# A change to a kernel

A Trainium2 kernel in raw Bass. Each change is traced through the code before it is run; then its result is given, and at the end why.

## The kernel

This version passes the check below. Parts that the changes do not touch are left out, as marked.

~~~python
from contextlib import ExitStack
import numpy as np
import concourse.bass as bass
from concourse import mybir
F32 = mybir.dt.float32
BF16 = mybir.dt.bfloat16
ALU = mybir.AluOpType
ACT = mybir.ActivationFunctionType
AX = mybir.AxisListType
P = 128
TPB = 2
ROWS = 257
HEADS_A, DIM_A, FEAT = 16, 8, 64
GH = 8
HEADS, DH, WIN = 8, 64, 64
UH = 4
EPS_LN, EPS_A = 1e-5, 1e-6
MASKED = -2.0 ** 100
def rotary_tables(tokens):
    half = np.arange(0, DH, 2, dtype=np.float32)
    inv = (1.0 / np.power(np.float32(10000.0), half / np.float32(DH))).astype(np.float32)
# ... lines 22 to 24 left out
    base = (half + np.float32(0.4 * DH)) / np.float32(1.4 * DH)
# ... lines 26 to 28 left out
    sign = np.concatenate([-np.ones(DH // 2), np.ones(DH // 2)])[None, :]
    tabs = [np.cos(fr) * sc * 8.0, sign * np.sin(fr) * sc * 8.0, np.cos(fr) / sc, sign * np.sin(fr) / sc]
    out = np.stack(tabs).astype(np.float32)
    return np.ascontiguousarray(out.reshape(4, tokens // P, P, DH).transpose(2, 0, 1, 3).reshape(P, -1))
def window_masks():
# ... lines 34 to 36 left out
    before = np.where(i > j, MASKED, 0.0)
# ... lines 38 to 40 left out
    both = [np.concatenate([first, odd], 0), np.concatenate([even, odd], 0)]
    return np.ascontiguousarray(np.stack([np.tile(m, (1, UH)) for m in both], 1).astype(np.float32).reshape(P, -1))
# ... lines 43 to 51 left out
def build(nc, x, w_qkv, w_out, b_out, rf, wqkv, q_scale, k_scale, wo, ln_g, ln_b, w1, b1, w2, b2, out,
          upto=5):
    B, N, D = x.shape
    assert N == TPB * P and D == P
    L, _, QKV = wqkv.shape
    INNER = QKV // 3
# ... lines 58 to 67 left out
    with ExitStack() as ctx:
        def sb(name, shape, dt=F32):
            return ctx.enter_context(nc.sbuf_tensor(name, shape, dt))
        def sem(name):
            return ctx.enter_context(nc.semaphore(name))
        x1_d = nc.dram_tensor("x1_d", [B, N, D], F32, kind="Internal").ap()
        y_d = [nc.dram_tensor(f"y{n}_d", [B, ROWS, D], F32, kind="Internal").ap() for n in range(2 * L)]
        ident = sb("ident", [P, P])
        ident_b = sb("ident_b", [P, P], BF16)
        zrow = sb("zrow", [B, D])
        half_neg = sb("half_neg", [P, 16])
        tabs = sb("tabs", [P, 4, TPB, DH])
        masks_f = sb("masks_f", [P, TPB, UH * P])
        masks = sb("masks", [P, TPB, UH * P], BF16)
# ... lines 82 to 87 left out
        bout = sb("bout", [P, D])
        wqkv_s = sb("wqkv_s", [P, L, QKV])
        wo_s = sb("wo_s", [P, L, INNER // P, D])
        w1_s = sb("w1_s", [P, L, 2 * HID])
        w2_s = sb("w2_s", [P, L, HC, D])
        scales = sb("scales", [P, 2 * L, 2, DH])
        ltab = sb("ltab", [P, L, 4, TPB, DH])
        lngb = sb("lngb", [P, L, 2])
        b1_s = sb("b1_s", [P, L, 2, HC])
        b2_s = sb("b2_s", [P, L, D])
        pairs = [ctx.enter_context(nc.psum_tensor(f"banks{2 * n}", [P, 1024], F32)) for n in range(4)]
        psA = [pairs[n][:, :] for n in range(4)]
        bank = [pairs[n // 2][:, 512 * (n % 2):512 * (n % 2) + 512] for n in range(8)]
# ... lines 101 to 106 left out
        set_done = sem("set_done")
# ... lines 108 to 110 left out
        def load(eng, dst, src):
            eng.dma_start(dst, src).then_inc(w_in, 16)
            n_w[0] += 16
        def load_late(eng, dst, src):
            eng.dma_start(dst, src).then_inc(late_in, 16)
            n_late[0] += 16
        block = ctx.enter_context(nc.Block())
        def setup_sync(sp):
# ... lines 119 to 128 left out
            load(sp, bout[:, :], b_out.rearrange("(a d) -> a d", a=1).broadcast_to([P, D]))
        def late_loads(sp, part):
            if part == 0:
# ... lines 132 to 135 left out
                load_late(sp, wqkv_s[:], wqkv.rearrange("l p n -> p l n"))
# ... lines 137 to 139 left out
            if part % 2 == 1:
                load_late(sp, wo_s[:, l], wo[l].rearrange("(c p) d -> p c d", p=P))
# ... lines 142 to 147 left out
            else:
# ... lines 149 to 151 left out
                load_late(sp, b2_s[:, l, :], b2[l:l + 1, :].broadcast_to([P, D]))
                for s, src in enumerate((q_scale, k_scale)):
                    load_late(sp, scales[:, 2 * l + s, 0, :], src[l:l + 1, :].broadcast_to([P, DH]))
                    load_late(sp, scales[:, 2 * l + s, 1, 0:DH // 2],
                              src[l:l + 1, DH // 2:DH].broadcast_to([P, DH // 2]))
                    load_late(sp, scales[:, 2 * l + s, 1, DH // 2:DH],
                              src[l:l + 1, 0:DH // 2].broadcast_to([P, DH // 2]))
        def setup_gpsimd(pool):
            nc.gpsimd.memset(ident[:], 0.0).then_inc(set_c, 1)
            pool.wait_ge(set_c, 1)
            nc.gpsimd.affine_select(out=ident[:], in_=ident[:], compare_op=ALU.not_equal, fill=1.0, base=0,
                                    pattern=[[-1, P]], channel_multiplier=1).then_inc(set_c, 1)
            nc.gpsimd.memset(half_neg[:], -0.5).then_inc(set_c, 1)
        def setup_vector(dve):
            nc.vector.memset(zrow[:], 0.0)
# ... lines 167 to 174 stand in the diff
            nc.vector.tensor_scalar(rfa[:], rfb[:], FEAT ** -0.5, None, ALU.mult)
# ... lines 176 to 182 stand in the diff
            nc.vector.tensor_copy(masks[:], masks_f[:]).then_inc(set_done, 1)
            for l in range(L):
                for a in range(4):
                    s = scales[:, 2 * l + a // 2, a % 2, :].unsqueeze(1).broadcast_to([P, TPB, DH])
                    nc.vector.tensor_tensor(ltab[:, l, a], tabs[:, a], s, ALU.mult).then_inc(set_done, 1)
        def late_done(eng):
            eng.wait_ge(set_done, N_LATE)
            eng.wait_ge(late_in, n_late[0])
# ... lines 191 to 195 left out
        def setup_done(eng):
            eng.wait_ge(set_done, N_SET)
            eng.wait_ge(set_c, 3)
            eng.wait_ge(w_in, n_w[0])
# ... lines 200 to 204 left out
        xa = sa("xa", [P, 2, TPB, D])
# ... lines 206 to 209 left out
        a_xn = sa("a_xn", [P, TPB, D])
# ... lines 211 to 219 left out
        a_y = sa("a_y", [P, TPB, D])
        xr = sa("xr", [P, 2, TPB, D])
        a_y2 = sa("a_y2", [P, TPB, D])
# ... lines 223 to 227 left out
        a_x1 = sa("a_x1", [P, 2, TPB, D])
        a_yo = sa("a_yo", [P, 2, TPB, D])
        A = {k: sem("A_" + k) for k in (
            "x_in0", "x_in1", "st", "mv", "ve", "rs", "xn", "xT_ps", "xT", "qk_ps", "v_ps", "sq", "v", "ss_ps",
            "ss", "nrm", "kf_ps", "kf", "qf_ps", "qf", "kv_ps", "kv", "o_ps", "rd", "o", "oT_ps", "oT", "w_ps",
            "y", "xr_in0", "xr_in1", "kvT_ps", "kvT", "rs_xn", "mv2", "mv3", "st2", "ve2", "rs2", "yn", "x1", "st3", "ve3", "rs3", "yo", "out0", "out1")}
        only_a.close()
        FT = 2 * TPB
        f_h = sb("f_h", [P, 2, FT, D])
        f_y = sb("f_y", [P, 2, FT, D])
        f_x1 = sb("f_x1", [P, 2, FT, D])
# ... lines 239 to 242 left out
        f_xn = sb("f_xn", [P, FT, D])
# ... lines 244 to 246 left out
        f_yb = sb("f_yb", [P, 2, FT, D])
        f_yn = sb("f_yn", [P, 2, FT, D])
# ... lines 249 to 252 left out
        f_ln = sb("f_ln", [P, FT, D])
        f_o = sb("f_o", [P, 2, FT, D])
        hs = sb("hs", [P, 2, TPB, D])
        yt = sb("yt", [P, 2, TPB, D])
        hT = sb("hT", [P, TPB, P])
        qraw = sb("qraw", [P, TPB, INNER])
        sq = sb("sq", [P, 2 * INNER])
        ss = sb("ss", [P, 2 * TPB, 2 * HEADS])
        rr = sb("rr", [P, 2 * TPB, 2 * HEADS])
        m1k = sb("m1k", [P, INNER])
        m2k = sb("m2k", [P, INNER])
        ka = sb("ka", [P, INNER])
        m1q = sb("m1q", [P, INNER])
        m2q = sb("m2q", [P, INNER])
        qrot = sb("qrot", [P, TPB, INNER])
# ... lines 268 to 287 stand in the diff
        def until(eng, s, v):
            if isinstance(v, int) and v <= 0:
                return
            eng.wait_ge(s, v)
        def apart(eng):
            eng.sem_inc(passed, 1)
        def inv_std(pool, ve, rs, mv, stats_ready, v, ve_sem, rs_sem):
            until(pool, stats_ready, v)
            apart(pool)
            nc.gpsimd.tensor_scalar(ve, mv, EPS_LN, None, ALU.add).then_inc(ve_sem, 1)
            pool.wait_ge(ve_sem, v)
            nc.gpsimd.tensor_tensor(rs, ve, half_neg[:, 0:ve.shape[-1]], ALU.pow).then_inc(rs_sem, 1)
        def stats(dve, src, st, mv, tiles, st_sem, v, mv_sem):
# ... lines 301 to 303 left out
            apart(dve)
# ... lines 305 to 307 left out
        def normal(dst, src, mv, rs, t):
            return nc.vector.tensor_scalar(dst[:, t, :], src[:, t, :], mv[:, t, 0:1], rs[:, t:t + 1],
                                           ALU.subtract, ALU.mult)
        class Stages:
            def __init__(self, i):
                def held(d):
                    return not isinstance(i, int) or 0 <= i - d < B
                self.load, self.pre, self.ahead = held(-3), held(-2), held(-1)
                self.now, self.behind, self.tail, self.last = held(0), held(1), held(2), held(3)
        def steps(eng, step, between=None):
            parts = {0: 0, 1: 1, 2: 2, B - 1: 3, B: 4}
            def one(i, odd=True):
                step(i, Stages(i), odd=odd)
                if between and isinstance(i, int) and i in parts:
# ... lines 322 to 324 left out
            with eng.Fori(5, B - 4, 2) as i:
                one(i)
                one(i + 1, odd=False)
            for i in range(B - 3, B + 3):
                one(i)
        def par_of(i, odd):
            return i % 2 if isinstance(i, int) else int(odd)
        def a_sync(sp, i, on, odd=True):
# ... lines 333 to 352 left out
        def a_pool(pool, i, on, odd=True):
            p = par_of(i, odd)
            k = i - 2
            if on.tail:
                inv_std(pool, a_ve2[:], a_rs2[:], a_mv2[:, :, 1], A["mv2"], k + 1, A["ve2"], A["rs2"])
                pool.wait_ge(A["yn"], k + 1)
                pool.wait_ge(A[f"xr_in{p}"], 16 * half_count(k))
                until(pool, A[f"out{p}"], 32 * (half_count(k) - 1))
                nc.gpsimd.tensor_tensor(a_x1[:, p], a_y2[:], xr[:, p], ALU.add).then_inc(A["x1"], 1)
            if on.pre:
                inv_std(pool, a_ve[:], a_rs[:], a_mv[:, :, 1], A["mv"], i + 3, A["ve"], A["rs"])
            if on.tail:
                inv_std(pool, a_ve3[:], a_rs3[:], a_mv3[:, :, 1], A["mv3"], k + 1, A["ve3"], A["rs3"])
        def a_act(act, i, on, odd=True):
            p = par_of(i, odd)
            n = i - 1
            if on.now:
                act.wait_ge(A["qk_ps"], i + 1)
                nc.scalar.activation(a_sq[:], bank[4][:], ACT.Square)
                nc.scalar.copy(qkT[:, p].rearrange("p a n -> p (a n)"), bank[4][:]).then_inc(A["sq"], 1)
            if on.behind:
                act.wait_ge(A["qf_ps"], n + 1)
                until(act, A["o_ps"], n)
                for g in range(2):
                    nc.scalar.activation(qf[:, 4 * g:4 * g + 4].rearrange("p j n -> p (j n)"), psA[g], ACT.Exp
                                         ).then_inc(A["qf"], 1)
            if on.now:
# ... lines 380 to 382 left out
                act.wait_ge(A["v_ps"], i + 1)
                until(act, A["kvT_ps"], i - 1)
                for t in range(TPB):
                    e = nc.scalar.copy(vaug[:, p, t, :, 0, :],
                                       bank[7][:, N + t * P:N + (t + 1) * P].rearrange("p (j e) -> p j e", e=16))
                e.then_inc(A["v"], 1)
            if on.ahead:
                act.wait_ge(A["xT_ps"], i + 2)
                nc.scalar.copy(a_xT[:], bank[6][:, 0:N]).then_inc(A["xT"], 1)
            if on.now:
# ... lines 393 to 395 left out
                for g in range(2):
                    nc.scalar.activation(kf[:, :, 512 * g:512 * g + 512].rearrange("p t (c n) -> p c t n", c=2),
                                         psA[g].rearrange("p (c t n) -> p c t n", c=2, t=TPB), ACT.Exp
                                         ).then_inc(A["kf"], 1)
        def a_pe(pe, i, on, odd=True):
# ... lines 401 to 418 left out
            if on.now:
                pe.wait_ge(A["sq"], i + 1)
                nc.tensor.matmul(bank[4][:], hones[:], a_sq[:], start=True, stop=True).then_inc(A["ss_ps"], 1)
            if on.tail:
# ... lines 423 to 426 left out
                m.then_inc(A["w_ps"], 1)
# ... lines 428 to 439 left out
            if on.now:
# ... lines 441 to 445 left out
                m.then_inc(A["v_ps"], 1)
# ... lines 447 to 468 left out
            if on.behind:
# ... lines 470 to 480 left out
                m.then_inc(A["o_ps"], 1)
        def a_dve(dve, i, on, odd=True):
# ... lines 483 to 485 left out
            if on.tail:
                dve.wait_ge(A["o_ps"], k + 1)
                nc.vector.tensor_scalar(a_rd[:], bank[7][:, N:2 * N], EPS_A, None, ALU.add).then_inc(A["rd"], 1)
                dve.wait_ge(A["rd"], 2 * k + 1)
                nc.vector.reciprocal(a_rr[:], a_rd[:]).then_inc(A["rd"], 1)
                dve.wait_ge(A["rd"], 2 * k + 2)
                until(dve, A["w_ps"], k)
                nc.vector.tensor_tensor(a_oT[:], bank[7][:, 0:N], a_rr[:], ALU.mult).then_inc(A["o"], 1)
# ... lines 494 to 502 left out
            if on.last:
                l = i - 3
                dve.wait_ge(A["rs3"], l + 1)
                until(dve, A[f"out{1 - p}"], 32 * (half_count(l) - 1))
# ... lines 507 to 509 left out
            if on.tail:
                dve.wait_ge(A["w_ps"], k + 1)
                nc.vector.tensor_tensor(a_y[:], bank[7][:, 0:N].rearrange("p (t d) -> p t d", d=D),
                                        bout[:].unsqueeze(1).broadcast_to([P, TPB, D]), ALU.add).then_inc(A["y"], 1)
                dve.wait_ge(A["y"], k + 1)
                stats(dve, a_y, a_st2, a_mv2, TPB, A["st2"], 2 * (k + 1), A["mv2"])
            if on.behind:
# ... lines 517 to 520 left out
                until(dve, A["o_ps"], n)
# ... lines 522 to 528 left out
            if on.tail:
# ... lines 530 to 533 left out
                j.then_inc(A["yn"], 1)
            if on.pre:
                dve.wait_ge(A[f"x_in{p}"], 16 * half_count(i + 2))
                until(dve, A["rs"], i + 2)
                stats(dve, xa[:, p], a_st, a_mv, TPB, A["st"], 2 * (i + 3), A["mv"])
            if on.tail:
                dve.wait_ge(A["x1"], k + 1)
                stats(dve, a_x1[:, p], a_st3, a_mv3, TPB, A["st3"], 2 * (k + 1), A["mv3"])
        def half_count(n):
            return n // 2 + 1
# ... lines 544 to 549 stand in the diff
                self.n = l * B + self.b
                self.x = 2 * self.n + self.t
                self.l = l
# ... lines 553 to 564 stand in the diff
                until(sp, T["hT_ps"], 2 * n - 2)
                for c, row in ((0, 1), (1, 0)):
                    sp.dma_start(hs[:, q, :, 64 * c:64 * c + 64],
                                 y_d[2 * l][bass.ds(b, 1), row:row + N, 64 * c:64 * c + 64].rearrange(
                                     "b (t p) d -> p (b t) d", p=P)).then_inc(T[f"h_in{q}"], 16)
            def load_y(b, q):
                until(sp, T["yn"], 2 * (l * B + b) - 2)
                sp.dma_start(yt[:, q], y_d[2 * l][bass.ds(b, 1), 1:ROWS, :].rearrange(
                    "b (t p) d -> p (b t) d", p=P)).then_inc(T[f"y_in{q}"], 16)
            def store(b, q):
                sp.wait_ge(T["yn"], 2 * (l * B + b) + 2)
                sp.dma_start(y_d[2 * l + 1][bass.ds(b, 1), 1:ROWS, :].rearrange("b (t p) d -> p (b t) d", p=P),
                             yn[:, q]).then_inc(T[f"out{q}"], 16)
            def early_values(X):
# ... lines 579 to 597 stand in the diff
                    return
                r = 2 * X.p + X.t
                pool.wait_ge(T["ss"], X.x + 1)
# ... lines 601 to 640 stand in the diff
                act.wait_ge(T["nb"], X.x + 1)
                until(act, T[("pe_ps", "po_ps")[e]], X.x)
                for j in range(UH):
# ... lines 644 to 717 stand in the diff
                dve.wait_ge(T["rr"], X.x + 1)
                dve.wait_ge(T["ka"], X.x + 1)
                until(dve, T["kT_ps"], X.x - 1)
                nc.vector.tensor_tensor(krot[:, X.t, :].rearrange("p (h d) -> p h d", d=DH),
# ... lines 722 to 867 stand in the diff
                for c in range(UH):
                    for w in range(2):
                        for e in range(2):
                            r = 64 * e
                            own = kT[r:r + 64, X.p, c, 1 - X.t, :]
                            q = qT[r:r + 64, X.t, c, 64 * w:64 * w + 64]
                            o = bank[e][64 * w:64 * w + 64, c * P:(c + 1) * P]
                            if w == 1:
                                m = nc.tensor.matmul(o, q, own, start=False, stop=True, skip_group_check=True)
                                if c == UH - 1 and e == 1:
                                    m.then_inc(T["s_ps"], 1)
                            elif X.t == 0:
                                nc.tensor.matmul(o[:, 0:64], q, own[:, 0:64], start=False, stop=True,
                                                 skip_group_check=True)
# ... lines 882 to 900 stand in the diff
            with eng.Fori(4, B - 2, 2) as i:
                step(i, 0)
                step(i + 1, 1)
            for i in range(B - 2, B + 2):
                step(i, i % 2)
        def halves(eng, l, slot):
            def step(i, p):
                for s in range(2):
                    slot(eng, l, i, p, s)
            return step
        M = B // 2
        A_BANK = (4, 5, 1)
        FIRST, REST = range(2), range(2, HC)
        def f_sync(sp, l, i, odd=False, load_next=True):
# ... lines 915 to 917 left out
            if not isinstance(m, int):
                apart(sp)
            until(sp, G["yb"], 1 * (m - 1))
            if not isinstance(m, int):
                apart(sp)
# ... lines 923 to 931 left out
            if l == L - 1 and isinstance(i, int) and i < 2:
# ... lines 933 to 939 left out
        def f_in_count(l, i):
            return 96 * (M // 2 * l) + 96 * half_count(i)
        def f_store(sp, l, i, odd=False):
            p = par_of(i, odd)
            m = l * M + i
            src, ready = (f_o, "o") if l == L - 1 else (f_yn, "yn")
# ... lines 946 to 954 left out
            if l == L - 1 and not (isinstance(i, int) and i + 2 >= M):
                f_x1_in(sp, i + 2, odd)
        def f_pool(pool, l, i, odd=False):
            p = par_of(i, odd)
            m = l * M + i
            inv_std(pool, f_ve[:], f_rs[:], f_mv[:, :, 1], G["mv"], m + 1, G["ve"], G["rs"])
        def f_pool_bias(pool, l, i, odd=False):
            p = par_of(i, odd)
            m = l * M + i
            until(pool, G["yn"], m - 1)
            nc.gpsimd.tensor_tensor(f_yb[:, p], f_y[:, p], b2_s[:, l, :].unsqueeze(1).broadcast_to([P, FT, D]),
                                    ALU.add).then_inc(G["yb"], 1)
        def f_pool_end(pool, l, i, odd=False):
            if l == L - 1:
# ... lines 969 to 971 left out
                pool.wait_ge(G[f"x1_in{p}"], 32 * half_count(i))
                until(pool, G[f"out{p}"], 32 * (M // 2 * l) + 32 * (half_count(i) - 1))
                nc.gpsimd.tensor_tensor(f_o[:, p], f_ln[:], f_x1[:, p], ALU.add).then_inc(G["o"], 1)
# ... lines 975 to 996 left out
        def f_dve_turned(dve, l, i, odd=False):
# ... lines 998 to 1001 left out
            nc.vector.tensor_scalar(f_hT[:, p, :], bank[0][:], lngb[:, l, 0:1], lngb[:, l, 1:2], ALU.mult, ALU.add
                                    ).then_inc(G["hT"], 1)
        def f_dve_gate(dve, l, i, chunks, odd=False):
            p = par_of(i, odd)
            m = l * M + i
            until(dve, G["w_ps"], m - 1)
            for c in chunks:
# ... lines 1009 to 1011 left out
                nc.vector.scalar_tensor_tensor(out=f_u[0:w, p, c, :], in0=bank[A_BANK[c]][0:w, :],
                                               scalar=b1_s[0:w, l, 0, c:c + 1], in1=f_g[0:w, c, :],
                                               op0=ALU.add, op1=ALU.mult).then_inc(G["u"], 1)
        def f_dve_out(dve, l, i, odd=False):
# ... lines 1016 to 1018 left out
            dve.wait_ge(G["w_ps"], m + 1)
            if l < L - 1:
                until(dve, G[f"out{p}"], 32 * (half_count(i) - 1) + 32 * (M // 2 * l))
            elif isinstance(i, int) and i < 2:
                until(dve, G[f"out{p}"], 32 * (M // 2 * l))
            nc.vector.tensor_tensor(f_yn[:, p].rearrange("p t d -> p (t d)"), f_yb[:, p].rearrange("p t d -> p (t d)"),
                                    bank[6 + p][:], ALU.add).then_inc(G["yn"], 1)
            if l == L - 1:
                dve.wait_ge(G["yn"], m + 1)
# ... lines 1028 to 1037 left out
        def f_pe_turn(pe, l, i, odd=False):
            m = l * M + i
            pe.wait_ge(G["xn"], m + 1)
            until(pe, G["hT"], m)
# ... lines 1042 to 1044 left out
        def f_pe_up(pe, l, i, chunks, odd=False):
            p = par_of(i, odd)
            m = l * M + i
            pe.wait_ge(G["hT"], m + 1)
# ... lines 1049 to 1057 left out
        def f_pe_down(pe, l, i, odd=False):
# ... lines 1059 to 1061 left out
            until(pe, G["yn"], m - 1)
# ... lines 1063 to 1066 left out
            j.then_inc(G["w_ps"], 1)
# ... lines 1068 to 1080 left out
        def phase(eng, k):
            eng.wait_ge(phase_end, k)
        @block.sync
        def _(sp):
            setup_sync(sp)
            steps(sp, lambda *a, **k: a_sync(sp, *a, **k), lambda part: late_loads(sp, part))
            for p in range(2):
                sp.wait_ge(A[f"out{p}"], 16 * B)
            sp.wait_ge(zero_out, 16 * 2 * L)
            sp.sem_inc(phase_end, 1)
            for l in range(L):
                phase(sp, 2 * l + 1)
                t_steps(sp, lambda i, p: t_sync(sp, l, i, p))
                for p in range(2):
                    sp.wait_ge(T[f"out{p}"], 8 * B * (l + 1))
# ... lines 1096 to 1170 left out
~~~

## The check

Each version is built for the chip and then run in the instruction-level simulator with its race detector on. The run must end, and the outputs must be finite and agree with the reference within bounds. A version can fail by a data race, a semaphore race, a deadlock, NaN or inf, wrong values, a read of memory that it has not written, or a refusal by the build. The simulator fills memory that was never written with NaN and refuses most reads of bytes that still belong to an earlier tile.

## Change 1, to the kernel above

~~~diff
--- before.py
+++ after.py
@@ -167,8 +167,6 @@
             nc.vector.memset(rfb[:], 0.0).then_inc(set_id, 1)
             nc.vector.memset(kvb[:], 0.0).then_inc(set_done, 1)
             nc.vector.memset(vaug[:], 1.0).then_inc(set_done, 1)
-            nc.vector.memset(vt[:], 1.0).then_inc(set_done, 1)
-            nc.vector.memset(ve[:], 1.0).then_inc(set_done, 1)
             dve.wait_ge(set_c, 2)
             nc.vector.tensor_copy(ident_b[:], ident[:]).then_inc(set_done, 1)
             dve.wait_ge(w_in, n_w[0])
@@ -176,7 +174,7 @@
             for c in range(4):
                 dve.wait_ge(set_ps, c + 1)
                 nc.vector.tensor_copy(wT[:, c, :], bank[c][:, 0:P]).then_inc(set_done, 1)
-        N_SET = 4 + 1 + 4
+        N_SET = 2 + 1 + 4
         N_LATE = N_SET + 1 + 4 * L
         def setup_late(dve):
             dve.wait_ge(late_in, n_late[0])
@@ -268,20 +266,21 @@
         krot = sb("krot", [P, TPB, INNER])
         qT = sb("qT", [P, TPB, 4, P])
         kT = sb("kT", [P, 2, 4, TPB, P])
-        vt = sb("vt", [P, 2, TPB, HEADS, DH + 1])
-        ve = sb("ve", [P, 2, HEADS, DH + 1])
+        vt = sb("vt", [P, 2, TPB, HEADS, DH])
+        ve = sb("ve", [P, 2, HEADS, DH])
         mx = sb("mx", [P, 2 * UH])
         nb = sb("nb", [P, TPB, 2 * UH])
         pr = sb("pr", [P, 2, UH, P])
         pT = sb("pT", [P, 2, UH, P])
+        ls = sb("ls", [P, 2, UH])
         rl = sb("rl", [P, 2, UH])
-        ot = sb("ot", [P, TPB, INNER])
         oT = sb("oT", [P, TPB, 4, P])
         yn = sb("yn", [P, 2, TPB, D])
         T = {k: sem("T_" + k) for k in (
             "h_in0", "h_in1", "y_in0", "y_in1", "ve0", "ve1", "hT_ps", "hT", "q_ps", "k_ps", "v_ps", "q", "qs", "ks", "v",
             "ss", "ssm", "rr", "qm", "qrot", "km", "ka", "krot", "qT_ps", "qT", "kT_ps", "kT", "s_ps", "mx", "nb",
-            "pe", "po", "pe_ps", "po_ps", "pTe", "pTo", "o_ps", "rl", "o", "oT_ps", "oT", "w_ps", "yn", "out0", "out1")}
+            "pe", "po", "le", "lo", "ne", "no", "pe_ps", "po_ps", "pTe", "pTo", "o_ps", "oT", "w_ps", "yn",
+            "out0", "out1")}
         G = {k: sem("F_" + k) for k in (
             "in0", "in1", "x1_in0", "x1_in1", "st", "mv", "ve", "rs", "xn", "hT_ps", "hT", "g_ps", "a_ps", "g", "u", "yb", "w_ps", "yn",
             "st2", "mv2", "ve2", "rs2", "ln", "o", "out0", "out1")}
@@ -544,6 +543,7 @@
         class Tile:
             def __init__(self, l, i, p, s, lag):
                 back, self.t = divmod(s - lag, 2)
+                self.end = 2 * B * (l + 1)
                 self.b = i + back
                 self.live = not isinstance(i, int) or 0 <= self.b < B
                 self.p = (p + back) % 2
@@ -553,12 +553,16 @@
         def swapped(on, src, dst, l, a, t):
             s4 = src.rearrange("p (h c d) -> p h c d", c=2, d=DH // 2)[:, :, ::-1, :]
             d4 = dst.rearrange("p (h c d) -> p h c d", c=2, d=DH // 2)
-            sin = ltab[:, l, a + 1, t, :].rearrange("p (c d) -> p c d", c=2).unsqueeze(1).broadcast_to([P, HEADS, 2, DH // 2])
+            sin = ltab[:, l, a + 1, t, :].rearrange("p (c d) -> p c d", c=2).unsqueeze(1).broadcast_to(
+                [P, HEADS, 2, DH // 2])
             return on.tensor_tensor(d4, s4, sin, ALU.mult)
         def straight(on, src, dst, l, a, t):
             cos = ltab[:, l, a, t, :].unsqueeze(1).broadcast_to([P, HEADS, DH])
             return on.tensor_tensor(dst.rearrange("p (h d) -> p h d", d=DH), src.rearrange("p (h d) -> p h d", d=DH),
                                     cos, ALU.mult)
+        def passed_tile(eng, s, X, d):
+            v = X.x + d + 1
+            until(eng, s, min(v, X.end) if isinstance(v, int) else v)
         def t_sync(sp, l, i, p):
             def load_h(b, q):
                 n = l * B + b
@@ -579,19 +583,20 @@
                 if not X.live:
                     return
                 sp.wait_ge(T["v"], X.x + 1)
-                until(sp, T["o_ps"], 4 * X.n - 4)
+                apart(sp)
+                until(sp, T["o_ps"], 2 * X.n - 2)
                 r = 64 * (1 - X.t)
                 sp.dma_start(ve[r:r + 64, X.p], vt[r:r + 64, X.p, X.t]).then_inc(T[f"ve{X.p}"], 16)
             def held(b):
                 return not isinstance(i, int) or 0 <= b < B
             if held(i + 1):
                 load_h(i + 1, 1 - p)
-            early_values(Tile(l, i, p, 0, 1))
+            early_values(Tile(l, i, p, 0, 2))
+            early_values(Tile(l, i, p, 1, 2))
             if held(i):
                 load_y(i, p)
             if held(i - 2):
                 store(i - 2, p)
-            early_values(Tile(l, i, p, 1, 1))
         def t_pool(pool, l, i, p, s):
             def power(X):
                 if not X.live:
@@ -601,40 +606,75 @@
                 apart(pool)
                 nc.gpsimd.tensor_scalar(ss[:, r, :], ss[:, r, :], 1e-24, None, ALU.max).then_inc(T["ssm"], 1)
                 pool.wait_ge(T["ssm"], X.x + 1)
-                until(pool, T["po"], X.x - 3)
+                until(pool, T["pe"], X.x - 3)
                 nc.gpsimd.tensor_tensor(rr[:, r, :], ss[:, r, :], half_neg[:], ALU.pow).then_inc(T["rr"], 1)
-            def rotate_q(X):
+            def turned_parts(X):
                 if not X.live:
                     return
                 pool.wait_ge(T["q"], X.x + 1)
                 until(pool, T["qrot"], X.x)
-                swapped(nc.gpsimd, qraw[:, X.t, :], m2q[:], l, 0, X.t)
-                straight(nc.gpsimd, qraw[:, X.t, :], m1q[:], l, 0, X.t).then_inc(T["qm"], 1)
+                straight(nc.gpsimd, qraw[:, X.t, :], m1q[:], l, 0, X.t)
+                swapped(nc.gpsimd, qraw[:, X.t, :], m2q[:], l, 0, X.t).then_inc(T["qm"], 1)
+            def add_q(X):
+                if not X.live:
+                    return
                 pool.wait_ge(T["qm"], X.x + 1)
                 until(pool, T["qT_ps"], X.x - 1)
                 nc.gpsimd.tensor_tensor(qrot[:, X.t, :], m1q[:], m2q[:], ALU.add).then_inc(T["qrot"], 1)
+            add_q(Tile(l, i, p, s, 1))
             power(Tile(l, i, p, s, 1))
-            rotate_q(Tile(l, i, p, s, 0))
+            turned_parts(Tile(l, i, p, s, 0))
+        def q_bank(X):
+            return bank[7 - X.t]
+        def k_bank(X):
+            return bank[6 + X.t]
+        def v_bank(X):
+            return bank[6 + X.t]
         def t_act(act, l, i, p, s):
+            def squares_k(X):
+                if not X.live:
+                    return
+                act.wait_ge(T["km"], X.x + 1)
+                until(act, T["ss"], X.x)
+                nc.scalar.activation(sq[:, INNER:], k_bank(X)[:], ACT.Square).then_inc(T["ks"], 1)
             def turned_h(X):
                 if not X.live:
                     return
                 act.wait_ge(T["hT_ps"], X.x + 1)
                 until(act, T["v_ps"], X.x - 1)
                 nc.scalar.copy(hT[:, X.t, :], bank[5][:, 0:P]).then_inc(T["hT"], 1)
-            def turned_o(X):
-                if not X.live:
-                    return
-                act.wait_ge(T["oT_ps"], X.x + 1)
+            def values(X):
+                if not X.live:
+                    return
+                act.wait_ge(T["v_ps"], X.x + 1)
+                until(act, T["o_ps"], X.x - 2)
+                nc.scalar.copy(vt[:, X.p, X.t].rearrange("p h d -> p (h d)"), v_bank(X)[:]).then_inc(T["v"], 1)
+            def weighed(X):
+                if not X.live:
+                    return
+                act.wait_ge(T["o_ps"], X.x + 1)
                 until(act, T["w_ps"], X.x - 1)
-                nc.scalar.copy(oT[:, X.t].rearrange("p j n -> p (j n)"), turn_bank(s, 0)[:]).then_inc(T["oT"], 1)
-            def values(X):
-                if not X.live:
-                    return
-                act.wait_ge(T["v_ps"], X.x + 1)
-                until(act, T["o_ps"], 2 * X.x - 4)
-                nc.scalar.copy(vt[:, X.p, X.t, :, 0:DH],
-                               project_bank(s, 0)[:].rearrange("p (h d) -> p h d", d=DH)).then_inc(T["v"], 1)
+                nc.scalar.copy(oT[:, X.t].rearrange("p j n -> p (j n)"), bank[4][:]).then_inc(T["oT"], 1)
+            def turned_odd(X):
+                if not X.live:
+                    return
+                act.wait_ge(T["po_ps"], X.x + 1)
+                until(act, T["o_ps"], X.x)
+                nc.scalar.copy(pT[:, 1].rearrange("p j n -> p (j n)"), bank[2][:]).then_inc(T["pTo"], 1)
+            def queries(X):
+                if not X.live:
+                    return
+                act.wait_ge(T["q_ps"], X.x + 1)
+                until(act, T["ss"], X.x)
+                nc.scalar.activation(sq[:, 0:INNER], q_bank(X)[:], ACT.Square).then_inc(T["qs"], 1)
+                until(act, T["qm"], X.x - 1)
+                nc.scalar.copy(qraw[:, X.t, :], q_bank(X)[:]).then_inc(T["q"], 1)
+            def turned_q(X):
+                if not X.live:
+                    return
+                act.wait_ge(T["qT_ps"], X.x + 1)
+                until(act, T["s_ps"], X.x - 1)
+                nc.scalar.copy(qT[:, X.t].rearrange("p j n -> p (j n)"), bank[3][:]).then_inc(T["qT"], 1)
             def exps(X, e):
                 if not X.live:
                     return
@@ -644,74 +684,77 @@
                     h = 2 * j + e
                     a = nc.scalar.activation(pr[:, e, j, :], bank[e][:, j * P:(j + 1) * P], ACT.Exp,
                                              bias=nb[:, X.t, UH * e + j:UH * e + j + 1],
-                                             scale=rr[:, 2 * X.p + X.t, h:h + 1])
+                                             scale=rr[:, 2 * X.p + X.t, h:h + 1], accum_out=ls[:, e, j:j + 1])
                 a.then_inc(T[("pe", "po")[e]], 1)
-            def queries(X):
-                if not X.live:
-                    return
-                act.wait_ge(T["q_ps"], X.x + 1)
-                until(act, T["qrot"], X.x - 1)
-                nc.scalar.copy(qraw[:, X.t, :], project_bank(s, 2)[:]).then_inc(T["q"], 1)
-            def turned_q(X):
-                if not X.live:
-                    return
-                act.wait_ge(T["qT_ps"], X.x + 1)
-                until(act, T["s_ps"], X.x - 1)
-                nc.scalar.copy(qT[:, X.t].rearrange("p j n -> p (j n)"), turn_bank(s, 2)[:]).then_inc(T["qT"], 1)
-            def turned_odd(X):
-                if not X.live:
-                    return
-                act.wait_ge(T["po_ps"], X.x + 1)
-                until(act, T["o_ps"], 2 * X.x)
-                nc.scalar.copy(pT[:, 1].rearrange("p j n -> p (j n)"), turn_bank(s, 3)[:]).then_inc(T["pTo"], 1)
             def turned_k(X):
                 if not X.live:
                     return
                 act.wait_ge(T["kT_ps"], X.x + 1)
                 until(act, T["s_ps"], X.x - 2)
-                nc.scalar.copy(kT[:, X.p, :, 1 - X.t, :], turn_bank(s, 4)[:].rearrange("p (j n) -> p j n", n=P)
+                nc.scalar.copy(kT[:, X.p, :, 1 - X.t, :], bank[3][:].rearrange("p (j n) -> p j n", n=P)
                                ).then_inc(T["kT"], 1)
-            def squares(X):
-                if not X.live:
-                    return
-                until(act, T["ss"], X.x)
-                nc.scalar.activation(sq[:, 0:INNER], project_bank(s, 2)[:], ACT.Square).then_inc(T["qs"], 1)
-                act.wait_ge(T["km"], X.x + 1)
-                nc.scalar.activation(sq[:, INNER:], project_bank(s, 1)[:], ACT.Square).then_inc(T["ks"], 1)
+            squares_k(Tile(l, i, p, s, 1))
             turned_h(Tile(l, i, p, s, 0))
-            turned_o(Tile(l, i, p, s, 3))
-            values(Tile(l, i, p, s, 1))
-            exps(Tile(l, i, p, s, 2), 0)
-            exps(Tile(l, i, p, s, 2), 1)
+            values(Tile(l, i, p, s, 2))
+            weighed(Tile(l, i, p, s, 4))
+            turned_odd(Tile(l, i, p, s, 3))
             queries(Tile(l, i, p, s, 0))
             turned_q(Tile(l, i, p, s, 1))
-            turned_odd(Tile(l, i, p, s, 2))
+            exps(Tile(l, i, p, s, 2), 1)
+            exps(Tile(l, i, p, s, 2), 0)
             turned_k(Tile(l, i, p, s, 1))
-            squares(Tile(l, i, p, s, 0))
         def t_dve(dve, l, i, p, s):
-            def rotate_k(X):
+            def share(X, e):
+                if not X.live:
+                    return
+                dve.wait_ge(T[("pe", "po")[e]], X.x + 1)
+                until(dve, T[("ne", "no")[e]], X.x)
+                nc.vector.reciprocal(rl[:, e], ls[:, e]).then_inc(T[("le", "lo")[e]], 1)
+                dve.wait_ge(T[("le", "lo")[e]], X.x + 1)
+                nc.vector.tensor_tensor(pr[:, e], pr[:, e], rl[:, e].unsqueeze(2).broadcast_to([P, UH, P]), ALU.mult
+                                        ).then_inc(T[("ne", "no")[e]], 1)
+            def sums(X):
+                if not X.live:
+                    return
+                dve.wait_ge(T["qs"], X.x + 1)
+                dve.wait_ge(T["ks"], X.x + 1)
+                until(dve, T["rr"], X.x - 3)
+                nc.vector.tensor_reduce(ss[:, 2 * X.p + X.t, :], sq[:].rearrange("p (h d) -> p h d", d=DH), AX.X,
+                                        ALU.add).then_inc(T["ss"], 1)
+            def peak(X):
+                if not X.live:
+                    return
+                dve.wait_ge(T["s_ps"], X.x + 1)
+                until(dve, T["nb"], X.x)
+                nc.vector.tensor_reduce(mx[:], psA[0].rearrange("p (j k) -> p j k", k=P), AX.X, ALU.max
+                                        ).then_inc(T["mx"], 1)
+            def add_k(X):
+                if not X.live:
+                    return
+                dve.wait_ge(T["km"], X.x + 1)
+                until(dve, T["krot"], X.x)
+                nc.vector.tensor_tensor(ka[:], m1k[:], m2k[:], ALU.add).then_inc(T["ka"], 1)
+            def minus_peak(X):
+                if not X.live:
+                    return
+                dve.wait_ge(T["mx"], X.x + 1)
+                until(dve, T["pe"], X.x - 1)
+                nc.vector.scalar_tensor_tensor(
+                    out=nb[:, X.t].rearrange("p (e j) -> p e j", e=2), in0=mx[:].rearrange("p (e j) -> p e j", e=2),
+                    scalar=-1.0, in1=rr[:, 2 * X.p + X.t, 0:HEADS].rearrange("p (j e) -> p e j", e=2),
+                    op0=ALU.mult, op1=ALU.mult).then_inc(T["nb"], 1)
+            def turned_even(X):
+                if not X.live:
+                    return
+                dve.wait_ge(T["pe_ps"], X.x + 1)
+                until(dve, T["o_ps"], X.x)
+                nc.vector.tensor_copy(pT[:, 0].rearrange("p j n -> p (j n)"), bank[2][:]).then_inc(T["pTe"], 1)
+            def swapped_k(X):
                 if not X.live:
                     return
                 dve.wait_ge(T["k_ps"], X.x + 1)
                 until(dve, T["ka"], X.x)
-                straight(nc.vector, project_bank(s, 1), m1k[:], l, 2, X.t)
-                swapped(nc.vector, project_bank(s, 1), m2k[:], l, 2, X.t).then_inc(T["km"], 1)
-            def residual(X):
-                if not X.live:
-                    return
-                if X.t == 0:
-                    dve.wait_ge(T[f"y_in{X.p}"], 16 * half_count(X.n))
-                    until(dve, T[f"out{X.p}"], 16 * (half_count(X.n) - 1))
-                dve.wait_ge(T["w_ps"], X.x + 1)
-                nc.vector.tensor_tensor(yn[:, X.p, X.t, :], yt[:, X.p, X.t, :], bank[4][:, 0:D], ALU.add
-                                        ).then_inc(T["yn"], 1)
-            def turned_even(X):
-                if not X.live:
-                    return
-                dve.wait_ge(T["pe_ps"], X.x + 1)
-                until(dve, T["o_ps"], 2 * X.x - 1)
-                nc.vector.tensor_copy(pT[:, 0].rearrange("p j n -> p (j n)"), turn_bank(s, 1)[:]
-                                      ).then_inc(T["pTe"], 1)
+                swapped(nc.vector, k_bank(X), m2k[:], l, 2, X.t)
             def norm_k(X):
                 if not X.live:
                     return
@@ -722,146 +765,58 @@
                                         ka[:].rearrange("p (h d) -> p h d", d=DH),
                                         rr[:, 2 * X.p + X.t, HEADS:].unsqueeze(2).broadcast_to([P, HEADS, DH]),
                                         ALU.mult).then_inc(T["krot"], 1)
-            def add_k(X):
-                if not X.live:
-                    return
-                dve.wait_ge(T["km"], X.x + 1)
-                until(dve, T["krot"], X.x)
-                nc.vector.tensor_tensor(ka[:], m1k[:], m2k[:], ALU.add).then_inc(T["ka"], 1)
-            def divide(X):
-                if not X.live:
-                    return
-                o = psA[2].rearrange("p (e n) -> p e n", e=2)[:, :, 0:UH * (DH + 1)].rearrange(
-                    "p e (j d) -> p e j d", d=DH + 1)
-                dve.wait_ge(T["o_ps"], 2 * X.x + 2)
-                until(dve, T["o"], X.x)
-                nc.vector.reciprocal(rl[:], o[:, :, :, DH]).then_inc(T["rl"], 1)
-                dve.wait_ge(T["rl"], X.x + 1)
-                until(dve, T["oT_ps"], X.x - 1)
-                nc.vector.tensor_tensor(ot[:, X.t].rearrange("p (j e d) -> p e j d", e=2, d=DH), o[:, :, :, 0:DH],
-                                        rl[:].unsqueeze(3).broadcast_to([P, 2, UH, DH]), ALU.mult
-                                        ).then_inc(T["o"], 1)
-            def sums(X):
-                if not X.live:
-                    return
-                dve.wait_ge(T["qs"], X.x + 1)
-                dve.wait_ge(T["ks"], X.x + 1)
-                until(dve, T["rr"], X.x - 3)
-                nc.vector.tensor_reduce(ss[:, 2 * X.p + X.t, :], sq[:].rearrange("p (h d) -> p h d", d=DH), AX.X,
-                                        ALU.add).then_inc(T["ss"], 1)
-            def peak(X):
-                if not X.live:
-                    return
-                dve.wait_ge(T["s_ps"], X.x + 1)
-                until(dve, T["nb"], X.x)
-                nc.vector.tensor_reduce(mx[:], psA[0].rearrange("p (j k) -> p j k", k=P), AX.X, ALU.max
-                                        ).then_inc(T["mx"], 1)
-                dve.wait_ge(T["mx"], X.x + 1)
-                until(dve, T["po"], X.x - 1)
-                nc.vector.scalar_tensor_tensor(
-                    out=nb[:, X.t].rearrange("p (e j) -> p e j", e=2), in0=mx[:].rearrange("p (e j) -> p e j", e=2),
-                    scalar=-1.0, in1=rr[:, 2 * X.p + X.t, 0:HEADS].rearrange("p (j e) -> p e j", e=2),
-                    op0=ALU.mult, op1=ALU.mult).then_inc(T["nb"], 1)
-            rotate_k(Tile(l, i, p, s, 0))
-            residual(Tile(l, i, p, s, 3))
-            turned_even(Tile(l, i, p, s, 2))
+            def residual(X):
+                if not X.live:
+                    return
+                if X.t == 0:
+                    dve.wait_ge(T[f"y_in{X.p}"], 16 * half_count(X.n))
+                    until(dve, T[f"out{X.p}"], 16 * (half_count(X.n) - 1))
+                dve.wait_ge(T["w_ps"], X.x + 1)
+                nc.vector.tensor_tensor(yn[:, X.p, X.t, :], yt[:, X.p, X.t, :], bank[5][:, 0:D], ALU.add
+                                        ).then_inc(T["yn"], 1)
+            def straight_k(X):
+                if not X.live:
+                    return
+                straight(nc.vector, k_bank(X), m1k[:], l, 2, X.t).then_inc(T["km"], 1)
+            share(Tile(l, i, p, s, 3), 0)
+            sums(Tile(l, i, p, s, 1))
+            peak(Tile(l, i, p, s, 2))
+            add_k(Tile(l, i, p, s, 1))
+            minus_peak(Tile(l, i, p, s, 2))
+            turned_even(Tile(l, i, p, s, 3))
+            swapped_k(Tile(l, i, p, s, 0))
             norm_k(Tile(l, i, p, s, 1))
-            add_k(Tile(l, i, p, s, 0))
-            divide(Tile(l, i, p, s, 2))
-            sums(Tile(l, i, p, s, 0))
-            peak(Tile(l, i, p, s, 1))
-        def turn_bank(s, k):
-            return bank[2 + (s + k) % 2]
-        def project_bank(s, k):
-            return bank[6 + (s + k) % 2]
+            share(Tile(l, i, p, s, 2), 1)
+            residual(Tile(l, i, p, s, 4))
+            straight_k(Tile(l, i, p, s, 0))
         def t_pe(pe, l, i, p, s):
             def turn(src, b, into):
                 for j in range(4):
                     m = nc.tensor.transpose(b[:, j * P:(j + 1) * P], src[:, j * P:(j + 1) * P], ident[:])
                 m.then_inc(into, 1)
-            def turn_o(X):
-                if not X.live:
-                    return
-                pe.wait_ge(T["o"], X.x + 1)
-                turn(ot[:, X.t], turn_bank(s, 0), T["oT_ps"])
+            def project_v(X):
+                if not X.live:
+                    return
+                passed_tile(pe, T["q"], X, 1)
+                nc.tensor.matmul(v_bank(X)[:], hT[:, X.t, :], wqkv_s[:, l, 2 * INNER:],
+                                 start=True, stop=True).then_inc(T["v_ps"], 1)
             def turn_h(X):
                 if not X.live:
                     return
                 pe.wait_ge(T[f"h_in{X.p}"], 32 * half_count(X.n))
-                until(pe, T["o"], X.x - 2)
+                until(pe, T["yn"], X.x - 4)
                 nc.tensor.transpose(bank[5][:, 0:P], hs[:, X.p, X.t, :], ident[:]).then_inc(T["hT_ps"], 1)
-            def project_v(X):
-                if not X.live:
-                    return
-                pe.wait_ge(T["ks"], X.x + 1)
-                nc.tensor.matmul(project_bank(s, 0)[:], hT[:, X.t, :], wqkv_s[:, l, 2 * INNER:],
-                                 start=True, stop=True).then_inc(T["v_ps"], 1)
-            def project_k(X):
-                if not X.live:
-                    return
-                pe.wait_ge(T["hT"], X.x + 1)
-                until(pe, T["qs"], X.x)
-                nc.tensor.matmul(project_bank(s, 1)[:], hT[:, X.t, :], wqkv_s[:, l, INNER:2 * INNER],
-                                 start=True, stop=True).then_inc(T["k_ps"], 1)
-            def out_project(X):
-                if not X.live:
-                    return
-                pe.wait_ge(T["oT"], X.x + 1)
-                for c in range(4):
-                    m = nc.tensor.matmul(bank[4][:, 0:D], oT[:, X.t, c, :], wo_s[:, l, c, :],
-                                         start=(c == 0), stop=(c == 3))
-                m.then_inc(T["w_ps"], 1)
-            def turn_even(X):
-                if not X.live:
-                    return
-                pe.wait_ge(T["pe"], X.x + 1)
-                turn(pr[:, 0].rearrange("p j n -> p (j n)"), turn_bank(s, 1), T["pe_ps"])
-            def project_q(X):
-                if not X.live:
-                    return
-                until(pe, T["v"], X.x)
-                nc.tensor.matmul(project_bank(s, 2)[:], hT[:, X.t, :], wqkv_s[:, l, 0:INNER],
-                                 start=True, stop=True).then_inc(T["q_ps"], 1)
-            def turn_q(X):
-                if not X.live:
-                    return
-                pe.wait_ge(T["qrot"], X.x + 1)
-                until(pe, T["oT"], X.x - 1)
-                turn(qrot[:, X.t], turn_bank(s, 2), T["qT_ps"])
             def turn_odd(X):
                 if not X.live:
                     return
-                pe.wait_ge(T["po"], X.x + 1)
-                pe.wait_ge(T["pTe"], X.x + 1)
-                turn(pr[:, 1].rearrange("p j n -> p (j n)"), turn_bank(s, 3), T["po_ps"])
-            def weigh(X, e):
-                if not X.live:
-                    return
-                pe.wait_ge(T[("pTe", "pTo")[e]], X.x + 1)
-                if e == 0:
-                    until(pe, T["yn"], X.x)
-                    if X.t == 1:
-                        pe.wait_ge(T[f"ve{X.p}"], 32 * half_count(X.n))
-                for j in range(UH):
-                    h = 2 * j + e
-                    o = bank[4 + e][:, j * (DH + 1):(j + 1) * (DH + 1)]
-                    early = vt[:, X.p, 0, h, :] if X.t == 0 else ve[:, X.p, h, :]
-                    nc.tensor.matmul(o[0:64], pT[:, e, j, 0:64], early, start=True, stop=True)
-                    m = nc.tensor.matmul(o[64:128], pT[:, e, j, 64:128], vt[:, X.p, X.t, h, :],
-                                         start=True, stop=True)
-                m.then_inc(T["o_ps"], 1)
-            def turn_k(X):
-                if not X.live:
-                    return
-                pe.wait_ge(T["krot"], X.x + 1)
-                pe.wait_ge(T["qT"], X.x + 1)
-                turn(krot[:, X.t], turn_bank(s, 4), T["kT_ps"])
+                pe.wait_ge(T["no"], X.x + 1)
+                until(pe, T["pTe"], X.x)
+                turn(pr[:, 1].rearrange("p j n -> p (j n)"), bank[2], T["po_ps"])
             def scores(X):
                 if not X.live:
                     return
                 pe.wait_ge(T["kT"], X.x + 1)
                 until(pe, T["pe"], X.x)
-                until(pe, T["po"], X.x)
                 for e in range(2):
                     nc.tensor.matmul(bank[e][:], ident_b[:], masks[:, X.t, :], start=True, stop=False,
                                      skip_group_check=True)
@@ -882,19 +837,75 @@
                             else:
                                 both = kT[r:r + 64, X.p, c, :, :].rearrange("p t (w k) -> p (t w) k", k=64)[:, 0:4:3, :]
                                 nc.tensor.matmul(o, q, both, start=False, stop=True, skip_group_check=True)
-            turn_o(Tile(l, i, p, s, 3))
+            def project_q(X):
+                if not X.live:
+                    return
+                pe.wait_ge(T["hT"], X.x + 1)
+                until(pe, T["ks"], X.x)
+                nc.tensor.matmul(q_bank(X)[:], hT[:, X.t, :], wqkv_s[:, l, 0:INNER],
+                                 start=True, stop=True).then_inc(T["q_ps"], 1)
+            def turn_q(X):
+                if not X.live:
+                    return
+                pe.wait_ge(T["qrot"], X.x + 1)
+                until(pe, T["kT"], X.x)
+                turn(qrot[:, X.t], bank[3], T["qT_ps"])
+            def turn_even(X):
+                if not X.live:
+                    return
+                pe.wait_ge(T["ne"], X.x + 1)
+                pe.wait_ge(T["pTo"], X.x + 1)
+                turn(pr[:, 0].rearrange("p j n -> p (j n)"), bank[2], T["pe_ps"])
+            def project_k(X):
+                if not X.live:
+                    return
+                until(pe, T["v"], X.x - 1)
+                nc.tensor.matmul(k_bank(X)[:], hT[:, X.t, :], wqkv_s[:, l, INNER:2 * INNER],
+                                 start=True, stop=True).then_inc(T["k_ps"], 1)
+            def out_project(X):
+                if not X.live:
+                    return
+                pe.wait_ge(T["oT"], X.x + 1)
+                passed_tile(pe, T["hT"], X, 4)
+                if isinstance(X.x, int) and X.x + 4 >= X.end:
+                    pe.wait_ge(T["yn"], X.x)
+                for c in range(4):
+                    m = nc.tensor.matmul(bank[5][:, 0:D], oT[:, X.t, c, :], wo_s[:, l, c, :],
+                                         start=(c == 0), stop=(c == 3))
+                m.then_inc(T["w_ps"], 1)
+            def weigh(X):
+                if not X.live:
+                    return
+                pe.wait_ge(T["pTe"], X.x + 1)
+                until(pe, T["oT"], X.x)
+                if X.t == 1:
+                    pe.wait_ge(T[f"ve{X.p}"], 32 * half_count(X.n))
+                for j in range(UH):
+                    for w in range(2):
+                        for e in range(2):
+                            h = 2 * j + e
+                            early = vt[:, X.p, 0, h, :] if X.t == 0 else ve[:, X.p, h, :]
+                            m = nc.tensor.matmul(bank[4][64 * e:64 * e + 64, j * P + 64 * w:j * P + 64 * w + 64],
+                                                 vt[:, X.p, X.t, h, :] if w else early,
+                                                 pT[:, e, j, 64 * w:64 * w + 64], start=True, stop=True)
+                m.then_inc(T["o_ps"], 1)
+            def turn_k(X):
+                if not X.live:
+                    return
+                pe.wait_ge(T["krot"], X.x + 1)
+                pe.wait_ge(T["qT"], X.x + 1)
+                turn(krot[:, X.t], bank[3], T["kT_ps"])
+            project_v(Tile(l, i, p, s, 2))
             turn_h(Tile(l, i, p, s, 0))
-            project_v(Tile(l, i, p, s, 1))
-            project_k(Tile(l, i, p, s, 0))
-            out_project(Tile(l, i, p, s, 3))
-            turn_even(Tile(l, i, p, s, 2))
+            turn_odd(Tile(l, i, p, s, 3))
+            scores(Tile(l, i, p, s, 2))
             project_q(Tile(l, i, p, s, 0))
             turn_q(Tile(l, i, p, s, 1))
-            turn_odd(Tile(l, i, p, s, 2))
-            weigh(Tile(l, i, p, s, 2), 0)
+            turn_even(Tile(l, i, p, s, 3))
+            project_k(Tile(l, i, p, s, 0))
+            out_project(Tile(l, i, p, s, 4))
+            weigh(Tile(l, i, p, s, 3))
             turn_k(Tile(l, i, p, s, 1))
-            weigh(Tile(l, i, p, s, 2), 1)
-            scores(Tile(l, i, p, s, 1))
         def t_steps(eng, step):
             for i in range(-1, 4):
                 step(i, i % 2)
~~~

### Trace

1. Hunks in order.
- Setup drops the memsets of `vt` and `ve`; `N_SET` becomes 2+1+4.
- `vt`, `ve` lose column 65; `ot` goes, `ls` comes; `rl`, `o`, `oT_ps` leave the semaphores; `le`, `lo`, `ne`, `no` enter.
- `Tile.end` and `passed_tile` are new.
- SP: `early_values` at lag 2, `o_ps` counted once per tile, `apart` added.
- Pool: `add_q` split off to lag 1; `power` waits on `pe`.
- Banks: q in 7-t, k and v in 6+t, turns in 2 and 3, `weigh` in 4, h and output projection in 5.
- ACT: `squares_k`, `weighed`, and `accum_out` into `ls`.
- DVE: `share` replaces `divide`; `peak` and `rotate_k` are split.
- PE: new order, transposed `weigh`.

2. Setup count. `set_done` increments left before `N_SET`: `kvb`, `vaug`, `ident_b`, four `wT` copies, 7 = 2+1+4. `N_LATE` follows from it. The removed ones column served the row sum, now `ls`. `values` writes all 512 columns of each `vt` half. The two DMAs fill `ve` partitions 64..127 (t=0) and 0..63 (t=1), and `weigh` reads `ve` only for t=1, behind `32 * half_count(X.n)`. No unwritten byte is read there. SBUF shrinks.

3. Lags. With slot s' = 2i+s, lag d handles tile s'-d: lag 3 gives (i-2, t=1) at s=0 and (i-1, t=0) at s=1. Lag 4 gives b=i-2. The last trip i=B+1 reaches b=B-1, so everything drains. Loop trips 4..B-3 stay inside live tiles.

4. Banks 6 and 7, tile x. Bank 6+t holds k(x), then q(x+1) (7-(1-t) = 6+t), then v(x), then k(x+2). q(x+1) waits `ks` >= x+1, and `squares_k` waited `km`, which covers both DVE reads. v(x) waits `q` >= x+2. k(x+2) waits `v` >= x+1. For the last tile there is no q(x+1), and `passed_tile` clamps to `q` >= end. Does v(last) overwrite k(last) before it is squared? PE ran `turn_k(last)` a slot earlier behind `krot`; `norm_k` waited `rr`, `power` waited `ss`, `sums` waited `ks`. Ordered.

5. Bank 5. `turn_h(x)` waits `yn` >= x-4, so residual x-5 has read. `out_project(x-4)` waits `hT` >= x+1, so ACT has read the transpose. `turn_h(x+1)` waits `yn` >= x-3. For the last four tiles `hT` clamps to end and `yn` >= X.x protects the previous sum. In the first slots of a layer, `turn_h(1)` follows `project_q(0)`, which waited `hT` >= 1.

6. Banks 2 and 3. `turn_odd(x)` waits `pTe` >= x, and `turn_even(x)` waits `pTo` >= x+1. `turn_q(x)` waits `kT` >= x, and `turn_k(x)` waits `qT` >= x+1. Each write has the earlier reader's semaphore.

7. Banks 0 and 1. `scores` lost its `po` wait. ACT now issues exps 1 before exps 0 and is strict FIFO according to the Trainium skill's PSUM page; `pe` is attached to the last activation, so `pe` >= x covers both. DVE's peak read precedes `nb`, which both exps waited for. The `rr` and `nb` reuse waits moved to `pe` for the same reason.

8. Row sums. `ls[:, e]` is overwritten by exps(x) only after `pe_ps`/`po_ps` >= x; that turn waited `ne`/`no` of x-1, after the reciprocal. `share` waits `pe`/`po`, then `le`/`lo` before using `rl`. `pr[:, e]` is [P,4,128] times [P,4,1] broadcast, all SBUF. Masked scores exponentiate to 0 and the peak contributes 1, so the sums are positive.

9. `weigh`. Stationary operand is 128 keys x 64, moving is 128 keys x 64 queries, output 64x64 at partition 64e, columns 128j+64w. Partition 64e+d of chunk j is feature 128j+64e+d, head 2j+e, which matches `wo_s` chunk c=j. All 16 blocks cover bank 4. Each `start=True` clears bits only, per the Trainium skill's PSUM page, and no group accumulates across calls, so earlier blocks keep their data. Early/own keys follow the old choice.

10. Is `vt` ready for `weigh` at t=0, with no `v` wait inside it? In the middle `project_k` waits `v` for tile s'-2. Near the end, tile end-2 has no live `project_k`. PE did wait `pTo` >= x+1 in `turn_even(x)`; `turned_odd(x)` is issued on ACT one slot after `values(x)`, FIFO. The same wait covers `pT[:, 1]`.

11. Reuse of `vt` and `ve`. `values(x)` waits `o_ps` >= x-2, so weigh x-3 is done. For x=2n that is tile 2(n-2)+1, which waited both `ve` DMAs, so their reads of `vt` ended. The DMA for n waits `o_ps` >= 2n-2, covering tile 2n-3. The two 16s of the next round cannot reach the semaphore before the current wait is met.

12. Other buffers. `hT[t]` is kept by `v_ps` >= x-1. `sq` halves wait `ss` >= x. `qraw` waits `qm` >= x-1, and both Pool reads precede that increment. `m1q`/`m2q` wait `qrot` >= x. `swapped_k` waits `ka` >= x; `km` comes from the later `straight_k`, and VectorE is strict FIFO. `minus_peak` reads `rr` after `norm_k(x)` waited for it a slot earlier. `oT` waits `w_ps` >= x-1.

13. Deadlock walk of a middle slot s'. PE: v(s'-2) needs q(s'-1), previous slot; h; `turn_odd(s'-3)` needs `no` from the previous slot; scores(s'-2) needs `kT` from the previous slot; q(s') needs ks(s'-1), first on ACT; `turn_q` needs `add_q`, first on Pool; `turn_even` needs share 0, first on DVE, and `turned_odd`; k(s') needs values(s'-2), whose place on ACT is before `queries`. DVE reaches `swapped_k` after sums, peak and `turned_even`, the first fed by `queries` of the previous slot and by `squares_k`, first on ACT, the other two by the PE work just listed; `norm_k` then frees `turn_k`. ACT exps 1 needs `nb`, issued before `swapped_k`; share 1 then follows. No cycle.

14. SP step i. `load_h(i+1)` comes first and is needed at slot 2i+2. The early DMAs wait for v at slot 2i+1 and are used at 2i+1 and later: the t=1 weigh runs at 2i+2. `store(i-2)` waits for `yn` of slot 2i+1. None of these needs the next load. First trip i=-1 loads b=0 only. Lines 1096 to 1170 are left out; nothing rests on them.

15. No fault was found. The riskiest access is v(last) over k(last) in bank 6+t; `pe.wait_ge(T["krot"], X.x + 1)` in `turn_k` closes it. Next is `weigh` of tile end-2, closed by `pe.wait_ge(T["pTo"], X.x + 1)`. The version is expected to pass.

Verdict before the run: it passes the check (chance of passing: 84 in 100).

### Result

The version passed the check. It also gave the right result on a Trainium2 chip.

## Why change 1 passed

A near version failed with a data race:

~~~text
PsumBankConflict: PSUM bank conflict (core 0): PE WRITE(banks4) and the earlier DVE READ(banks4) both use PSUM bank 5, partitions 0-31, and nothing orders them: the earlier instruction is DVE instruction #1714 and engine PE is only synchronized with DVE instructions through #1713.
Prior Instruction I-5041 : DVE TensorTensor wait:S[T_w_ps]>=63 out=[dt.float32@yn_set+256:[[512, 128], [1, 128]]] in=[dt.float32@yt_set+256:[[512, 128], [1, 128]], dt.float32@banks4_set+512:[[1024, 128], [1, 128]]] op=AluOpType.add  update:S[T_yn]++1
[cut]
~~~

From that version to this one:

~~~diff
--- before.py
+++ after.py
@@ -868,4 +868,6 @@
                 pe.wait_ge(T["oT"], X.x + 1)
                 passed_tile(pe, T["hT"], X, 4)
+                if isinstance(X.x, int) and X.x + 4 >= X.end:
+                    pe.wait_ge(T["yn"], X.x)
                 for c in range(4):
                     m = nc.tensor.matmul(bank[5][:, 0:D], oT[:, X.t, c, :], wo_s[:, l, c, :],
~~~

The tightest place is PSUM bank 5, which `turn_h` and `out_project` share. In the middle of a layer, `turn_h` of tile x+4 waits for `yn` >= x, so residual x-1 has read its sum before `out_project` of tile x overwrites it.

For the last four tiles of a layer that later `turn_h` is not live, and `passed_tile` clamps the `hT` wait to `X.end`, which says nothing about the residual. Three of the four are still ordered. In its slot PE has already passed `turn_even`, whose `ne` wait is met by a `share` that the in-order VectorE runs after the previous residual. For the very last tile `turn_even` is dead as well. `pe.wait_ge(T["yn"], X.x)` alone orders that write.

The near version lacked this line. Its message names a DVE add with `S[T_w_ps]>=63`, reading bank 5 and raising `T_yn`: the residual of tile 62. PE was synchronized only through #1713, one short of #1714. The PE writer is cut from the message. It is likely the first matmul of `out_project` of tile 63, the last of a layer if `X.end` is 64 there (B is not printed).

The deciding rule, that two engines may not use one bank and quadrant unordered, is stated by the message and by the Trainium skill's PSUM page.

The trace in hindsight. The forecast was right. Step 5 decided it: it separates the last four tiles, where `hT` clamps, and names `yn` >= X.x as the guard. It does not find that only the last of the four depends on that line.

One step is false in a detail. Step 14 says the early DMAs are "used at 2i+1 and later"; `ve` is read only by the t=1 weigh, of tile 2i-1, so first at slot 2i+2. The other numbers recount correctly.

The pass settles for the simulator the deadlock walk of step 13 and the bank 6 and 7 ordering of step 4; the chip run gave right values. Step 14 set the left-out lines 1096 to 1170 aside without resting on them.

To carry over. When a pipelined kernel relies on a later tile's wait to protect a shared PSUM bank, list which of those waits are still live for the last tiles, and check that a clamped wait still covers the bank's last reader.
